# A change to a kernel

A Trainium2 kernel in raw Bass. Each change is traced through the code before it is run; then its result is given, and at the end why.

## The inputs

From the reference program:

~~~python
kernel_name = 'mk_decoder_preln_d2_seqx_r8_f08f6e'
~~~

The reference program's inputs, by name, type and shape:

~~~text
x: float32 [8, 128, 128]
ctx_768: float32 [8, 77, 96]
L0_attn_Wq: float32 [128, 1024]
L0_attn_Wkv: float32 [128, 2048]
L0_attn_Wo: float32 [1024, 128]
L0_attn_bo: float32 [128]
L0_attn_rel_emb: float32 [32, 16]
L0_xattn_Wq: float32 [128, 128]
L0_xattn_bq: float32 [128]
L0_xattn_Wk: float32 [96, 128]
L0_xattn_bk: float32 [128]
L0_xattn_Wv: float32 [96, 128]
L0_xattn_bv: float32 [128]
L0_xattn_Wo: float32 [128, 128]
L0_xattn_bo: float32 [128]
L0_ffn_gate_w: float32 [16, 128]
L0_ffn_expert_bias: float32 [16]
L0_ffn_w_gate: float32 [16, 128, 128]
L0_ffn_w_up: float32 [16, 128, 128]
L0_ffn_w_down: float32 [16, 128, 128]
L0_ffn_shared_gate_w: float32 [128, 128]
L0_ffn_shared_up_w: float32 [128, 128]
L0_ffn_shared_down_w: float32 [128, 128]
L1_attn_Wqkv: float32 [128, 384]
L1_attn_bqkv: float32 [384]
L1_attn_Wout: float32 [128, 128]
L1_attn_bout: float32 [128]
L1_attn_gamma: float32 [128]
L1_attn_beta: float32 [128]
L1_attn_W1: float32 [128, 512]
L1_attn_b1: float32 [512]
L1_attn_W2: float32 [512, 128]
L1_attn_b2: float32 [128]
L1_xattn_Wq: float32 [128, 128]
L1_xattn_bq: float32 [128]
L1_xattn_Wk: float32 [96, 128]
L1_xattn_bk: float32 [128]
L1_xattn_Wv: float32 [96, 128]
L1_xattn_bv: float32 [128]
L1_xattn_Wo: float32 [128, 128]
L1_xattn_bo: float32 [128]
L1_ffn_Wg: float32 [128, 8]
L1_ffn_W1: float32 [8, 128, 512]
L1_ffn_b1: float32 [8, 512]
L1_ffn_W2: float32 [8, 512, 128]
L1_ffn_b2: float32 [8, 128]
~~~

## The kernel

This version passes the check below. Parts that the changes do not touch are left out, as marked.

~~~python
from contextlib import ExitStack
import numpy as np
import concourse.bass as bass
from concourse import mybir
F32 = mybir.dt.float32
BF16 = mybir.dt.bfloat16
F32R = mybir.dt.float32r
ALU = mybir.AluOpType
ACT = mybir.ActivationFunctionType
AX = mybir.AxisListType.X
P = 128
B = 8
T = B * P
PAIRS = B // 2
PT2 = 2 * P
H = 16
# ... lines 17 to 19 left out
CKV = 96
# ... lines 21 to 30 left out
NG = 4
HG = 4
# ... lines 33 to 38 left out
def shape_constants():
# ... lines 40 to 42 left out
    for _, rows, h0, nh in BLOCKS:
# ... lines 44 to 48 left out
        assert at == rows
# ... lines 50 to 66 left out
def program(nc, a, out, scratch, spread0):
    ctx = ExitStack()
    def tools(stack, tag):
        def sb(name, shape, dt=F32):
            return stack.enter_context(nc.sbuf_tensor(f"{tag}{name}", shape, dt))
        def ps(name, shape=(P, 512), dt=F32):
            return stack.enter_context(nc.psum_tensor(f"{tag}{name}", list(shape), dt))
        def sem(name):
            return stack.enter_context(nc.semaphore(f"{tag}{name}"))
        return sb, ps, sem
    sb, _, gsem = tools(ctx, "")
    x_all = sb("x_all", [P, B, P])
    xn_all = sb("xn_all", [P, B, P])
    xnT_all = sb("xnT_all", [P, T])
    consts = sb("consts", [P, 2 * P + 2 * H + E1 + HG])
    ident = consts[:, 0:P]
    earlier_f = consts[:, P:2 * P]
    head_of = consts[:, 2 * P:2 * P + H]
    own = consts[:, 2 * P + H:2 * P + 2 * H]
    rank = consts[:, 2 * P + 2 * H:2 * P + 2 * H + E1]
    head_in_group = consts[:, 2 * P + 2 * H + E1:]
    rows = sb("rows", [P, 8, P])
    bo_a0, bo_x0, bout_a1, b2_a1, gamma, beta, bo_x1 = (rows[:, k, :] for k in range(7))
    cols = sb("cols", [P, 16])
# ... lines 91 to 108 left out
    eps_pow = sb("eps_pow", [P, B])
# ... lines 110 to 113 left out
    stats_done, mv_done, rstd_done, normed, turn_done, copied = (
        gsem(s) for s in ("ln_stats", "ln_mv", "ln_rstd", "ln_normed", "ln_turned", "ln_copied"))
    norms = [0]
# ... lines 117 to 121 left out
    def norm_vector(dve, n):
        for h in range(2):
            half = slice(HB * h, HB * h + HB)
            for b in range(HB * h, HB * h + HB):
                dve.bn_stats(stats[:, b, :], x_all[:, b, :]).then_inc(stats_done, 1)
            for b in range(HB * h, HB * h + HB):
                dve.wait_ge(stats_done, B * n + b + 1)
                dve.bn_aggr(mv[:, b, :], stats[:, b, :]).then_inc(mv_done, 1)
            dve.wait_ge(mv_done, (B + 2) * n + (HB + 1) * h + HB)
            dve.tensor_scalar(var[:, half], mv[:, half, 1], LN_EPS, None, ALU.add).then_inc(mv_done, 1)
        for b in range(B):
            dve.wait_ge(rstd_done, 2 * n + b // HB + 1)
            dve.tensor_scalar(xn_all[:, b, :], x_all[:, b, :], mv[:, b, 0:1], rstd[:, b:b + 1],
                              ALU.subtract, ALU.mult).then_inc(normed, 1)
    def norm_gpsimd(pool, n):
        for h in range(2):
            half = slice(HB * h, HB * h + HB)
            pool.wait_ge(mv_done, (B + 2) * n + (HB + 1) * (h + 1))
            pool.tensor_tensor(rstd[:, half], var[:, half], eps_pow[:, half], ALU.pow).then_inc(rstd_done, 1)
    def norm_tensor(pe, n, turned, half=None):
        for b in range(B) if half is None else range(HB * half, HB * half + HB):
            pe.wait_ge(normed, B * n + b + 1)
            pe.transpose(turned[b // 4][:, P * (b % 4):P * (b % 4) + P], xn_all[:, b, :], ident).then_inc(turn_done, 1)
    def norm_scalar(act, n, turned, half=None):
# ... lines 146 to 174 stand in the diff
            sb, ps, sem = tools(st, "su_")
            bv = [sb(f"bv{l}", [NKV, P]) for l in range(2)]
            hot = sb("hot", [32, 2 * P])
            rel = sb("rel", [32, H])
            relT = sb("relT", [H, 2 * P])
            reversed0 = sb("reversed0", [P, H, P])
            ctxT = sb("ctxT", [CKV, B * NKV])
            wk = sb("wk", [CKV, 2, P])
            wv = sb("wv", [CKV, 2 * P])
            p_rel = ps("p_rel", (H, 2 * P))
            p_k = [ps(f"p_k{j}") for j in range(4)]
            p_v = [ps(f"p_v{j}", (NKV, 2, 2 * P)) for j in range(2)]
            ld_rel, ld_ctx, ld_x, ld_bias, ld_bv = (sem(n) for n in ("ld_rel", "ld_ctx", "ld_x", "ld_bias", "ld_bv"))
            rel_mm, rel_out, rel_dram, bias_out = (sem(n) for n in ("rel_mm", "rel_out", "rel_dram", "bias_out"))
            k_mm, k_out, v_mm, v_out, ones_set, eps_set = (
                sem(n) for n in ("k_mm", "k_out", "v_mm", "v_out", "ones_set", "eps_set"))
            block = st.enter_context(nc.Block())
            @block.sync
            def _(sp):
                sp.dma_start(rel[:, :], a["L0_attn_rel_emb"]).then_inc(ld_rel, 16)
                sp.dma_start(hot[:, :], a["hot"]).then_inc(ld_rel, 16)
                sp.dma_start(x_all[:, :, :], a["x"].rearrange("b t d -> t b d")).then_inc(ld_x, 16)
# ... lines 197 to 213 left out
                for k, name in enumerate(("L0_attn_bo", "L0_xattn_bo", "L1_attn_bout", "L1_attn_b2", "L1_attn_gamma",
                                          "L1_attn_beta", "L1_xattn_bo")):
                    sp.dma_start(rows[:, k, :], a[name].rearrange("(o n) -> o n", o=1).to_broadcast([P, P])).then_inc(ld_rest, 16)
# ... lines 217 to 220 left out
            def _(act):
                act.dma_start(ctxT[:, :], a["ctxT"]).then_inc(ld_ctx, 16)
                for l, tag in ((0, "L0_xattn_"), (1, "L1_xattn_")):
                    act.dma_start(wk[:, l, :], a[tag + "Wk"]).then_inc(ld_ctx, 16)
                    act.dma_start(wv[:, P * l:P * l + P], a[tag + "Wv"]).then_inc(ld_ctx, 16)
                act.dma_start(consts[:, :], a["consts"]).then_inc(ld_ctx, 16)
                act.dma_start(cols[:, :], a["cols"]).then_inc(ld_ctx, 16)
                act.wait_ge(rel_mm, 1)
                act.activation(relT[:, :], p_rel[:, :], ACT.Copy).then_inc(rel_out, 1)
                act.wait_ge(ld_ctx, 16 * 7)
                for l in range(2):
                    for j in range(2):
                        act.wait_ge(k_mm, 2 * l + j + 1)
                        act.activation(ctx_kT[l][:, 4 * j:4 * j + 4, :], p_k[2 * l + j][:, 0:4 * NKV], ACT.Identity,
                                       bias=cols[:, 3 * l + 1:3 * l + 2]).then_inc(k_out, 1)
                act.wait_ge(ld_bias, 16)
                act.activation(bias0[:, :, :], free(reversed0[:, 0, P - 1:P], [[P, H], [-1, P]]),
                               ACT.Copy).then_inc(bias_out, 1)
                norm_scalar(act, 0, [k[:, :] for k in p_k[2:4]])
            @block.tensor
            def _(pe):
                pe.wait_ge(ld_rel, 32)
                pe.matmul(p_rel[:, :], rel[:, :], hot[:, :], start=True, stop=True).then_inc(rel_mm, 1)
                pe.wait_ge(ld_ctx, 16 * 7)
                for l in range(2):
                    for j in range(2):
                        pe.matmul(p_k[2 * l + j][:, 0:4 * NKV], wk[:, l, :], ctxT[:, 4 * NKV * j:4 * NKV * (j + 1)],
                                  start=True, stop=True).then_inc(k_mm, 1)
                for b in range(B):
                    if b >= 4 and b % 2 == 0:
                        pe.wait_ge(v_out, b - 2)
                    pe.matmul(p_v[(b // 2) % 2][:, b % 2, :], ctxT[:, NKV * b:NKV * b + NKV], wv[:, :],
                              start=True, stop=True).then_inc(v_mm, 1)
                pe.wait_ge(k_out, 4)
                norm_tensor(pe, 0, [k[:, :] for k in p_k[2:4]])
            @block.vector
            def _(dve):
                for l in range(2):
                    dve.memset(vx[l][:, :, :, DH], 1.0).then_inc(ones_set, 1)
                dve.wait_ge(ld_x, 16)
                norm_vector(dve, 0)
                dve.wait_ge(ld_bv, 32)
                for c in range(PAIRS):
                    dve.wait_ge(v_mm, 2 * c + 2)
                    for l in range(2):
                        src = p_v[c % 2][:, :, P * l:P * l + P].rearrange("p b (h d) -> p b h d", d=DH)
                        dve.tensor_tensor(vx[l][:, 2 * c:2 * c + 2, :, 0:DH], src,
                                          free(bv[l][:, :], [[0, 2], [DH, H], [1, DH]]), ALU.add).then_inc(v_out, 1)
            @block.gpsimd
            def _(pool):
                pool.memset(eps_pow[:, :], -0.5).then_inc(eps_set, 1)
                pool.wait_ge(eps_set, 1)
                norm_gpsimd(pool, 0)
    def attention0(bias0, w0):
# ... lines 275 to 277 left out
        with ExitStack() as st:
            sb, ps, sem = tools(st, "a0_")
# ... lines 280 to 294 left out
            fb = [ps(f"fill{j}") for j in range(2)]
            sbk = [ps(f"score{j}", (P, NG, P)) for j in range(2)]
            tb = [ps(f"turn{j}", (P, NG, P)) for j in range(2)]
            ob = [ps(f"pv{j}", (P, NG, P)) for j in range(2)]
            names = ("xs_ready", "zeros_set", "fill_done", "fill_out", "scores_done", "biased", "max_done", "shifted",
                     "exp_done", "turn_done", "turned_out", "pv_done", "recip_done", "normed", "oT_done", "oT_act",
                     "oT_dve", "y_done", "y_free", "kblk_done", "ld", "cast", "one_set", "landed0", "landed1")
            S = {n: sem(n) for n in names}
            block = st.enter_context(nc.Block())
# ... lines 304 to 312 left out
            def _(pe):
                pe.wait_ge(ld_w, 32)
                def body(i, last):
                    def fill(k):
                        hg, what = divmod(k, 3)
                        hg %= 4
                        if k >= 2:
                            pe.wait_ge(S["fill_out"], (16 * i if i is not None else 0) + fills_out(k - 2))
# ... lines 321 to 332 left out
                    if i is None:
# ... lines 334 to 338 left out
                    for n in range(G + 2):
# ... lines 340 to 351 left out
                        if 1 <= n <= G:
# ... lines 353 to 356 left out
                            for h in range(NG):
                                mm = pe.transpose(tb[g % 2][:, h, :], p[g % 2][:, h, :], ident)
# ... lines 359 to 400 left out
            def _(act):
                def body(i, last):
                    def fill_out(k):
                        hg, what = divmod(k, 3)
                        act.wait_ge(S["fill_done"], (FILLS * i if i is not None else 0) + k + 1)
# ... lines 406 to 420 left out
                    if i is None:
                        act.activation(xs[:, :], xnT_all[:, 0:PT2], ACT.Copy).then_inc(S["xs_ready"], 1)
# ... lines 423 to 426 left out
                    for n in range(G + 1):
# ... lines 428 to 430 left out
                        if n >= 1:
# ... lines 432 to 435 left out
                            act.activation(pT[g % 2][:, :, :], tb[g % 2][:, :, :], ACT.Copy).then_inc(S["turned_out"], 1)
# ... lines 437 to 443 left out
                        if n == 6 and not last:
                            act.activation(xs[:, :], xnT_all[:, bass.ds(PT2 * i + PT2, PT2)],
# ... lines 446 to 456 left out
            def _(dve):
# ... lines 458 to 460 left out
                with dve.Fori(0, PAIRS, 1) as i:
# ... lines 462 to 492 left out
                    xp = x_all[:, bass.ds(2 * i, 2), :]
                    dve.tensor_tensor(xp, xp, y[:, :, :], ALU.add).then_inc(x_done, 1)
            @block.sync
            def _(sp):
                sp.dma_start(pick_f[:, :], a["pick"]).then_inc(S["ld"], 16)
                sp.dma_start(gate_w[:, :], a["gate_wT"]).then_inc(S["ld"], 16)
                sp.dma_start(ebias[:, :], a["L0_ffn_expert_bias"].rearrange("(o n) -> o n", o=1).to_broadcast(
                    [P, E0])).then_inc(S["ld"], 16)
                sp.dma_start(wg[:, :], a["L1_ffn_Wg"]).then_inc(S["ld"], 16)
                sp.dma_start(b2[:, :], a["L1_ffn_b2"]).then_inc(S["ld"], 16)
                for e in range(E0 + 1):
                    if e >= 2:
                        sp.wait_ge(we_split, 2 * (e - 1))
                    sp.dma_start(raw[e % 2][:, :], a["experts0"][e].rearrange("p k m -> p (k m)")).then_inc(
                        S[f"landed{e % 2}"], 16)
                sp.wait_ge(S["ld"], 80)
            @block.gpsimd
            def _(pool):
                pool.memset(one[:, :], 1.0).then_inc(S["one_set"], 1)
                for l in range(2):
                    for b in range(B):
                        pool.tensor_tensor(kblk[l][:, b, :].rearrange("p (h k) -> p h k", h=HG),
                                           free(ctx_kT[l][:, b, :], [[0, HG], [1, NKV]]),
                                           free(head_in_group, [[1, HG], [0, NKV]]),
                                           ALU.mult).then_inc(S["kblk_done"], 1)
                pool.memset(ones[:, :], 1.0).then_inc(S["cast"], 1)
                pool.tensor_copy(earlier[:, :], earlier_f).then_inc(S["cast"], 1)
                pool.tensor_copy(ident_bf[:, :], ident).then_inc(S["cast"], 1)
                pool.wait_ge(S["ld"], 80)
                pool.tensor_copy(pick[:, :, :].rearrange("p e m -> p (e m)"), pick_f[:, :]).then_inc(S["cast"], 1)
                pool.wait_ge(S["one_set"], 1)
                for e in range(E0 + 1):
                    hi, lo = (k[:, e, :, :].rearrange("p k m -> p (k m)") for k in (we_hi, we_lo))
                    pool.wait_ge(S[f"landed{e % 2}"], 16 * (e // 2 + 1))
                    pool.tensor_tensor(hi, raw[e % 2][:, :], free(one[:, :], [[0, 3 * P]]), ALU.mult).then_inc(we_split, 1)
                    pool.wait_ge(we_split, 2 * e + 1)
                    pool.tensor_tensor(lo, raw[e % 2][:, :], hi.bitcast(F32), ALU.subtract).then_inc(we_split, 1)
    def cross_attention(l, loads=None):
# ... lines 531 to 534 left out
        with ExitStack() as st:
            sb, ps, sem = tools(st, f"x{l}_")
# ... lines 537 to 545 left out
            sbk = [ps(f"score{j}", (P, 2, 512)) for j in range(2)]
            tb = ps("turn", (P, 2, 512))
            ob = ps("pv", (P, 4 * P))
            bk = ps("back", (P, 4 * P))
            back = bk[:, :].rearrange("p (h c) -> p h c", c=32)
            norms[0] += 1
            norm = norms[0]
            turned = [tb[:, j, :] for j in range(2)]
# ... lines 554 to 566 left out
            block = st.enter_context(nc.Block())
# ... lines 568 to 572 left out
            if loads is not None:
                @block.sync
                def _(sp):
                    loads(sp)
            @block.tensor
            def _(pe):
                for j in range(2):
                    norm_tensor(pe, norm, turned, half=j)
                    pe.wait_ge(copied, 2 * norm + j + 1)
                    pe.matmul(sbk[j][:, 0, :], wqx[l][:, :], xnT_all[:, 512 * j:512 * j + 512], start=True,
                              stop=True).then_inc(S["q_done"], 1)
                pe.wait_ge(S["pv_zeroed"], since["pv_zeroed"] + 1)
                for n in range(2 * SLOTS + 5):
                    b = batch_at(n, 7)
                    if b is not None:
# ... lines 588 to 608 left out
                    if not odd and 0 <= k < SLOTS:
# ... lines 610 to 615 left out
                        if k >= 2:
                            pe.wait_ge(S["xn_done"], since["xn_done"] + k - 1)
                            mm = pe.transpose(bk[:, P:2 * P], xn_all[:, k - 2, :], ident)
# ... lines 619 to 632 left out
                    if 0 <= k < STEPS:
# ... lines 634 to 636 left out
                        for u in range(2):
                            for j in range(HG):
                                mm = pe.transpose(tb[0:NKV, u, P * j:P * j + P], p[k % 2][:, u, j, :], ident)
                        mm.then_inc(S["turn_done"], 1)
                    b = batch_at(n, 4)
                    if b is not None:
# ... lines 643 to 651 left out
            def _(act):
                act.preload_act_table(ACT.Exp)
                for j in range(2):
                    norm_scalar(act, norm, turned, half=j)
                    act.wait_ge(S["q_done"], since["q_done"] + j + 1)
                    act.activation(q[:, 512 * j:512 * j + 512], sbk[j][:, 0, :], ACT.Identity,
                                   bias=cols[:, 3 * l:3 * l + 1]).then_inc(S["q_out"], 1)
                for n in range(2 * SLOTS + 5):
                    k, odd = divmod(n - 6, 2)
                    if not odd and 0 <= k < SLOTS:
# ... lines 662 to 666 left out
                        if k >= 2:
                            act.activation(xnT_all[:, P * (k - 2):P * (k - 1)], bk[:, P:2 * P],
                                           ACT.Copy).then_inc(S["xT_out"], 1)
                    b = batch_at(n, 3)
                    if b is not None:
# ... lines 672 to 676 left out
                    if 0 <= k < STEPS:
# ... lines 678 to 680 left out
                        act.activation(pT[k % 2][:, :, :], tb[0:NKV, :, :], ACT.Copy).then_inc(S["turned_out"], 1)
# ... lines 682 to 688 left out
            def _(dve):
                norm_vector(dve, norm)
                dve.memset(ob[:, :], 0.0).then_inc(S["pv_zeroed"], 1)
                for n in range(2 * B + 8):
# ... lines 693 to 703 left out
                    if b is not None:
                        dve.wait_ge(S["y_done"], since["y_done"] + b + 1)
                        dve.wait_ge(S["with_bias"], since["with_bias"] + 1)
                        dve.tensor_tensor(x_all[:, b, :], sbk[n % 2][:, 0, SPARE:SPARE + P], x_all[:, b, :],
                                          ALU.add).then_inc(S["x_out"], 1)
                    b = batch_at(n, 8)
                    if b is not None:
                        dve.wait_ge(S["x_out"], since["x_out"] + b + 1)
                        dve.bn_stats(stats[:, b, :], x_all[:, b, :]).then_inc(S["stats_done"], 1)
# ... lines 713 to 721 left out
                    if b is not None:
# ... lines 723 to 728 left out
                    if b is not None:
# ... lines 730 to 737 left out
            def _(pool):
                norm_gpsimd(pool, norm)
                pool.wait_ge(normed, B * (norm + 1))
                pool.tensor_tensor(x_all[:, :, :], x_all[:, :, :], free(bo, [[0, B], [1, P]]),
                                   ALU.add).then_inc(S["with_bias"], 1)
                for n in range(2 * B + 8):
                    maxima = free(m[n % 2][:, 0, 0:1], [[HG, 2], [1, HG], [0, NKV]])
                    if l == 0 and n < STEPS:
                        pool.wait_ge(S["max_done"], since["max_done"] + n + 1)
                        pool.tensor_tensor(s[n % 2][:, :, :, :], s[n % 2][:, :, :, :], maxima,
                                           ALU.subtract).then_inc(S["shifted"], 1)
                    b = batch_at(n, 8)
                    if b is not None:
                        pool.wait_ge(S["var_done"], since["var_done"] + b + 1)
                        pool.tensor_tensor(rstd[:, b:b + 1], var[:, b:b + 1], eps_pow[:, b:b + 1],
                                           ALU.pow).then_inc(S["rstd_done"], 1)
                        pool.wait_ge(S["rstd_done"], since["rstd_done"] + b + 1)
                        pool.tensor_scalar(xn_all[:, b, :], x_all[:, b, :], mv[:, b, 0:1], rstd[:, b:b + 1],
                                           ALU.subtract, ALU.mult).then_inc(S["xn_done"], 1)
    def store():
        with ExitStack() as st:
            _, _, sem = tools(st, "st_")
            stored = sem("stored")
            block = st.enter_context(nc.Block())
            @block.sync
            def _(sp):
                sp.dma_start(out.rearrange("b t d -> t b d"), x_all[:, :, :]).then_inc(stored, 16)
                sp.wait_ge(stored, 16)
    with ctx:
        with ExitStack() as early:
            sb0, _, _ = tools(early, "w0_")
            bias0 = sb0("bias", [P, H, P])
            w0 = (sb0("wq", [P, H * DH0]), sb0("wkv", [P, 2 * H * DH0]), sb0("wo", [P, 8, P]))
            setup_and_bias(bias0, w0)
# ... lines 772 to 778 stand in the diff
    left, n = comb, before
    for k in range(3):
        part = parts[:, :, 32 * k:32 * k + experts]
        dve.tensor_copy(part, left).then_inc(split, 1)
        n += 1
        dve.wait_ge(split, n)
        if k < 2:
            dve.tensor_tensor(rest[:, :, 0:experts], left, part, ALU.subtract).then_inc(split, 1)
            n += 1
            dve.wait_ge(split, n)
            left = rest[:, :, 0:experts]
def mixture0(nc, tools, spread, x_all, xnT_all, consts, tables, w_hi, w_lo, w_split):
    ident = consts[:, 0:P]
    _, _, _, _, gate_w, ebias, _, _, _, routing = tables
    HALF = T // 2
    HB = B // 2
    SHARED = E0
    UNITS = [(SHARED, 0), (SHARED, 1)] + [(e, half) for half in range(2) for e in range(E0)]
    ROUTED = 2
    N = len(UNITS)
# ... lines 799 to 801 left out
    with ExitStack() as st:
        sb, ps, sem = tools(st, "e0_")
# ... lines 804 to 813 left out
        gb = [ps(f"gate{j}") for j in range(2)]
        ub = [ps(f"up{j}") for j in range(3)]
        yb = [ps(f"y{j}") for j in range(2)]
        rb = ps("route")
# ... lines 818 to 820 left out
        S = {n: sem(n) for n in names} | routing
        block = st.enter_context(nc.Block())
# ... lines 823 to 825 left out
        def _(sp):
            for half in range(2):
                part = slice(HALF * half, HALF * half + HALF)
                sp.wait_ge(S["wT_ready"], half + 1)
                sp.dma_start(spread[:, part], wT[:, part]).then_inc(S["spread_out"], 16)
                sp.wait_ge(S["spread_out"], 16 * (half + 1))
                for u in range(N):
                    e, of = UNITS[u]
                    if e == SHARED or of != half:
                        continue
                    k = routed(u)
                    if k >= NC:
                        sp.wait_ge(S["weighted"], k - NC + 1)
                    sp.dma_start(c[k % NC][:, :], spread[e:e + 1, part].to_broadcast([P, HALF])).then_inc(
                        S[f"c_landed{k % NC}"], 16)
        @block.tensor
        def _(pe):
# ... lines 843 to 877 left out
            for b in range(B):
                mm = pe.matmul(logits[:, b, :], xnT_all[:, P * b:P * b + P], gate_w[:, :], start=True, stop=True)
# ... lines 880 to 894 left out
        def _(act):
# ... lines 896 to 909 left out
            for half in range(2):
                part = slice(HALF * half, HALF * half + HALF)
                act.activation(x_hi[:, part], xnT_all[:, part], ACT.Copy).then_inc(S["x_hi_done"], 1)
# ... lines 913 to 929 left out
        def _(pool):
            for u in range(ROUTED, N):
                k = routed(u)
                pool.wait_ge(S["gated"], u + 1)
                pool.wait_ge(S[f"c_landed{k % NC}"], 16 * (k // NC + 1))
                if k >= 2:
                    pool.wait_ge(S["made"], u - 1)
                pool.tensor_tensor(gc[k % 2][:, :], g[u % 2][:, :], c[k % NC][:, :], ALU.mult).then_inc(S["weighted"], 1)
        @block.vector
        def _(dve):
            for half in range(2):
                part = slice(HALF * half, HALF * half + HALF)
                dve.wait_ge(S["x_hi_done"], half + 1)
                dve.tensor_tensor(x_lo[:, part], xnT_all[:, part], x_hi[:, part].bitcast(F32),
# ... lines 944 to 972 left out
                    by = gc[routed(u) % 2]
                dve.tensor_tensor(h[u % 2][:, :], ub[u % 3][:, :], by[:, :], ALU.mult).then_inc(S["made"], 1)
            def low_part(u):
                dve.wait_ge(S["hi_done"], u + 1)
                if u >= 2:
                    dve.wait_ge(S["y_done"], u - 1)
                dve.tensor_tensor(h_lo[u % 2][:, :], h[u % 2][:, :], h_hi[u % 2][:, :].bitcast(F32),
                                  ALU.subtract).then_inc(S["lo_done"], 1)
            def add_out(half):
                dve.wait_ge(S["turn_done"], half + 1)
                xp = x_all[:, HB * half:HB * half + HB, :]
                dve.tensor_tensor(xp, rb[:, :].rearrange("p (b d) -> p b d", d=P), xp, ALU.add).then_inc(S["added"], 1)
            dve.wait_ge(S["scored"], 1)
            route(0)
            for u in range(N):
                values(u)
                low_part(u)
                if u == 1:
                    route(1)
# ... lines 992 to 998 stand in the diff
    own = consts[:, 2 * P + H:2 * P + 2 * H]
    SC = float(DH) ** -0.5
    NF = FF // P
    SPLIT = 512
    GROUPS = [[c for c in CLASSES if c[3] < SPLIT], [c for c in CLASSES if c[3] >= SPLIT]]
    GBLOCKS = [[k for k in BLOCKS if k[0] < SPLIT], [k for k in BLOCKS if k[0] >= SPLIT]]
    WIDTH = [SPLIT, KEYCOLS - SPLIT]
    VALUES = [(0, 0, 2, 1, 1, 128, None), (0, 2, 4, 2, 2, 64, 0), (0, 6, 4, 4, 4, 32, 128), (0, 10, 4, 4, 8, 16, 256),
              (64, 14, 2, 2, 16, 8, 320)]
    XK = 336
    NGP = 4
    NSH = 2 * len(CLASSES)
    NTO = 6
    EVAC, TURN, PV, NORM = 1, 2, 3, 4
    HB = B // 2
    HT = HB * P
    def shifts(n):
        return len(CLASSES) * ((n + 1) // 2) + len(GROUPS[0]) * ((n + 1) % 2)
    def turns(n):
        return 3 * ((n + 1) // 2) + (n + 1) % 2
    with ExitStack() as top:
        sb, _, top_sem = tools(top, "a1_")
# ... lines 1021 to 1029 left out
        kb = keys_or_relu[:, :].rearrange("p (b k) -> p b k", b=B)
        vm = sb("vm", [P, B, H, DH + 1])
        s = [sb(f"s{j}", [P, SPLIT]) for j in range(4)]
        p = [sb(f"p{j}", [P, SPLIT]) for j in range(4)]
        pT = [sb(f"pT{j}", [P, 4, P]) for j in range(2)]
        m = sb("m", [P, 2, H])
        r = sb("r", [P, 2, H])
        o = sb("o", [P, B, P])
        oT = sb("oT", [P, T])
        y = sb("y", [P, B, P])
        hh = sb("hh", [P, B, P])
        hT = oT
        rl = keys_or_relu[:, 0:NF * T].rearrange("p (f t) -> p f t", f=NF)
        st6 = sb("st6", [P, B, 6])
        mv = sb("mv", [P, B, 2])
        var = sb("var", [P, B])
        rstd = sb("rstd", [P, B])
        ld = top_sem("ld")
        def loads(sp):
            sp.dma_start(wqkv[:, :], a["L1_attn_Wqkv"]).then_inc(ld, 16)
# ... lines 1050 to 1062 stand in the diff
                     "up_done", "relu_done", "down_done")
            S = {n: sem(n) for n in names}
            block = st.enter_context(nc.Block())
            def pairs(engine, lag, body):
                body(0, True, range(NGP))
                with engine.Fori(1, PAIRS, 1) as i:
                    body(i, False, range(NGP))
# ... lines 1070 to 1079 stand in the diff
                for h in range(2):
                    pe.wait_ge(S["xk_ready"], 4 * h + 4)
                    for b in range(HB * h, HB * h + HB):
                        for row, h0, nh, reps, _, keys, at in VALUES:
                            lhs = xnT_all[:, P * b:P * b + P] if at is None else xk[:, b, at:at + reps * keys]
                            mm = pe.matmul(tb[h][row:row + reps * keys, b % HB, DH * h0:DH * (h0 + nh)], lhs,
                                           wqkv[:, 2 * P + DH * h0:2 * P + DH * (h0 + nh)], start=True, stop=True)
                    mm.then_inc(S["v_done"], 1)
                def body(i, first, steps):
                    last = isinstance(i, int) and i == PAIRS
                    for n in steps:
                        if not last:
                            b, g = divmod(n, 2)
                            pe.wait_ge(S["kb_done"], NSH * i + shifts(n))
                            if g == 0:
                                pe.wait_ge(S["q_ready"], 2 * i + b + 1)
                            if not first:
                                pe.wait_ge(S["shifted"], NSH * i + shifts(n - 4))
                            else:
                                pe.wait_ge(S["qk_out"], 4)
# ... lines 1100 to 1103 left out
                        if here(first, last, k):
# ... lines 1105 to 1110 left out
                            for j, (col, n_rows, _, _) in enumerate(GBLOCKS[g]):
                                at = col - SPLIT * g
                                mm = pe.transpose(tb[g][0:n_rows, j, :], p[k % 4][:, at:at + n_rows], ident)
# ... lines 1114 to 1131 left out
                              wout[:, :], start=True, stop=True).then_inc(S["y_done"], 1)
                for h in range(2):
                    pe.wait_ge(S["h_ready"], h + 1)
                    for b in range(HB * h, HB * h + HB):
                        mm = pe.transpose(tb[h][:, b % HB, :], hh[:, b, :], ident)
                    mm.then_inc(S["hT_done"], 1)
                    pe.wait_ge(S["hT_out"], h + 1)
                    for f in range(NF):
                        if h == 1:
                            pe.wait_ge(S["relu_done"], f + 1)
                        pe.matmul(sbk[f][:, :], w1[:, P * f:P * f + P], hT[:, HT * h:HT * h + HT],
                                  start=True, stop=True).then_inc(S["up_done"], 1)
                for h in range(2):
                    for b in range(HB * h, HB * h + HB):
                        for f in range(NF):
                            pe.wait_ge(S["relu_done"], NF * h + f + 1)
                            mm = pe.matmul(pv[h][:, P * (b % HB):P * (b % HB) + P], rl[:, f, P * b:P * b + P], w2[:, f, :],
                                           start=(f == 0), stop=(f == NF - 1))
                    mm.then_inc(S["down_done"], 1)
            @block.scalar
# ... lines 1152 to 1157 stand in the diff
                                       ACT.Copy).then_inc(S["xk_ready"], 1)
                    for k, j in enumerate((1, 0)):
                        act.wait_ge(S["qk_done"], 2 * h + k + 1)
                        act.activation((q, kk)[j][:, HT * h:HT * h + HT], sbk[2 * h + j][:, :], ACT.Identity,
                                       bias=cols[:, 6 + j:7 + j]).then_inc(S["qk_out"], 1)
                act.wait_ge(S["qk_out"], 4)
                act.wait_ge(S["vm_set"], 3)
                act.activation(qs[0][:, :], q[:, 0:P], ACT.Copy).then_inc(S["q_ready"], 1)
                def body(i, first, steps):
                    last = isinstance(i, int) and i == PAIRS
                    for n in steps:
                        if not last:
                            b, g = divmod(n, 2)
                            if g == 0:
                                act.wait_ge(S["scores_done"], NGP * i + n + 1)
                                act.activation(qs[1 - b][:, :], q[:, bass.ds(PT2 * i + P * (b + 1), P)],
                                               ACT.Copy).then_inc(S["q_ready"], 1)
                            act.wait_ge(S["shifted"], NSH * i + shifts(n))
                            if not first:
                                act.wait_ge(S["turn_done"], NGP * i + n - 3)
# ... lines 1178 to 1180 left out
                        if here(first, last, k):
                            g = k % 2
                            act.wait_ge(S["turn_done"], NGP * i + k + 1)
                            if not first or k >= 2:
                                act.wait_ge(S["pv_done"], NGP * i + k - 1)
                            if g == 0:
                                act.activation(pT[0][:, :, :], tb[0][:, :, :], ACT.Copy).then_inc(S["turned_out"], 1)
                            else:
                                for j, (_, n_rows, _, _) in enumerate(GBLOCKS[1]):
                                    act.activation(pT[1][0:n_rows, j, :], tb[1][0:n_rows, j, :],
                                                   ACT.Copy).then_inc(S["turned_out"], 1)
                pairs(act, EVAC, body)
                for h in range(2):
                    act.wait_ge(S["oT_done"], HB * (h + 1))
                    act.activation(oT[:, HT * h:HT * h + HT], sbk[h][:, :], ACT.Identity,
                                   bias=cols[:, 8:9]).then_inc(S["oT_out"], 1)
                for h in range(2):
                    act.wait_ge(S["hT_done"], h + 1)
                    act.wait_ge(S["y_done"], B)
                    act.activation(hT[:, HT * h:HT * h + HT], tb[h][:, :, :], ACT.Copy).then_inc(S["hT_out"], 1)
                    for f in range(NF):
                        act.wait_ge(S["up_done"], NF * h + f + 1)
                        act.activation(rl[:, f, HT * h:HT * h + HT], sbk[f][:, :], ACT.Relu,
# ... lines 1204 to 1209 stand in the diff
                        keys = P // stride
                        dst = free(kb[:, bass.ds(b, 1), col:col + nh * keys], [[keys, nh], [1, keys]])
                        pool.tensor_tensor(dst, free(kk[:, bass.ds(P * b, P)], [[0, nh], [stride, keys]]),
                                           free(head_of[:, h0:h0 + nh], [[1, nh], [0, keys]]),
                                           ALU.mult).then_inc(S["kb_done"], 1)
                for k in range(4):
                    h = slice(HB * (k % 2), HB * (k % 2) + HB)
                    pool.wait_ge(S["var_ready"], k + 1)
# ... lines 1218 to 1223 stand in the diff
                dve.tensor_copy(vm[:, :, :, DH], free(own, [[0, B], [1, H]])).then_inc(S["vm_set"], 1)
                for h in range(2):
                    dve.wait_ge(S["v_done"], h + 1)
                    for r0, r1, h0, h1 in ((0, P, 0, 10), (0, 64, 10, 14), (64, 80, 14, 16)):
                        src = tb[h][r0:r1, :, DH * h0:DH * h1].rearrange("p b (h d) -> p b h d", d=DH)
                        dve.tensor_tensor(vm[r0:r1, HB * h:HB * h + HB, h0:h1, 0:DH], src,
                                          free(own[r0:r1, h0:h1], [[0, HB], [1, h1 - h0], [0, DH]]),
                                          ALU.mult).then_inc(S["v_out"], 1)
                def body(i, first, steps):
                    last = isinstance(i, int) and i == PAIRS
                    for n in steps:
                        if not last:
                            b, g = divmod(n, 2)
                            before = shifts(n - 1)
                            dve.wait_ge(S["scores_done"], NGP * i + n + 1)
                            for h0, nh, stride, col in GROUPS[g]:
                                keys, c0 = P // stride, col - SPLIT * g
                                dve.tensor_reduce(m[:, b, h0:h0 + nh],
                                                  free(sbk[n][:, c0:c0 + nh * keys], [[keys, nh], [1, keys]]),
                                                  AX, ALU.max).then_inc(S["max_done"], 1)
# ... lines 1244 to 1279 left out
                ys, hs, xs, ns = halves(y), halves(hh), halves(x_all), halves(xn_all)
# ... lines 1281 to 1296 left out
def mixture1(nc, a, tools, cross_attention, x_all, xn_all, xnT_all, consts, tables):
    ident = consts[:, 0:P]
    rank = consts[:, 2 * P + 2 * H:2 * P + 2 * H + E1]
    pick, ident_bf, earlier, ones, _, _, wg, b2, x_done, routing = tables
    NF = FF // P
    with ExitStack() as top:
        sb, _, top_sem = tools(top, "m1_")
# ... lines 1304 to 1326 left out
        def loads(sp):
            for e in range(2):
                load(sp, e, e)
                load_bias(sp, e, e)
        cross_attention(1, loads)
        HALF = T // 2
        with ExitStack() as st:
            sb, ps, sem = tools(st, "e1_")
# ... lines 1335 to 1342 left out
            hb = [ps(f"h{j}") for j in range(4)]
            cb = [ps(f"weight{j}") for j in range(2)]
            yb = [ps(f"y{j}") for j in range(2)]
            lb, pos1, pos2 = (k[:, 0:B * E1].rearrange("p (b e) -> p b e", b=B) for k in (cb[0], cb[1], yb[1]))
            turned = cb[0][0:CKV, :].bitcast(BF16)
# ... lines 1348 to 1350 left out
            block = st.enter_context(nc.Block())
            UNITS = 2 * E1
            @block.sync
            def _(sp):
                sp.wait_ge(S["y_done"], 1)
                with sp.Fori(1, E1 // 2, 1) as i:
                    for j in range(2):
                        sp.wait_ge(S["w2_split"], 2 * (2 * i + j - 1))
                        load(sp, j, 2 * i + j)
                        sp.wait_ge(S["y_done"], 4 * i + 2 * (j - 1))
                        load_bias(sp, j, 2 * i + j)
            @block.tensor
            def _(pe):
# ... lines 1364 to 1394 left out
                for b in range(B):
                    mm = pe.matmul(lb[:, b, :], xnT_all[:, P * b:P * b + P], wg[:, :], start=True, stop=True)
# ... lines 1397 to 1407 left out
                for pos, mine in ((pos1, mbf1), (pos2, mbf2)):
                    pe.matmul(pos, earlier[:, :], mine[:, :, :], start=True, stop=False)
                    if pos is pos2:
# ... lines 1411 to 1418 left out
                for b in range(B):
                    mm = pe.transpose(turned[:, P * b:P * b + P], parts[:, b, :], ident_bf[:, :])
# ... lines 1421 to 1440 left out
            def _(act):
# ... lines 1442 to 1464 left out
                for k in range(2):
                    part = slice(HALF * k, HALF * k + HALF)
                    act.activation(x_hi[:, part], xnT_all[:, part], ACT.Copy).then_inc(S["x_hi_done"], 1)
# ... lines 1468 to 1473 left out
                act.activation(wT[:, :], turned, ACT.Copy).then_inc(S["wT_ready"], 1)
# ... lines 1475 to 1483 left out
            def _(pool):
                pool.memset(parts[:, :, :], 0.0).then_inc(S["zeroed"], 1)
                pool.memset(acc[:, :, :], 0.0).then_inc(S["zeroed"], 1)
                pool.memset(one[:, :], 1.0).then_inc(S["zeroed"], 1)
                pool.wait_ge(S["zeroed"], 3)
                def split(hi, lo, full, done, count):
                    pool.tensor_tensor(hi, full, free(one[:, :], [[0, FF]]), ALU.mult).then_inc(done, 1)
                    pool.wait_ge(done, 2 * count + 1)
                    pool.tensor_tensor(lo, full, hi.bitcast(F32), ALU.subtract).then_inc(done, 1)
                def split_expert(e, j, lot, first):
                    pool.wait_ge(landed[j], 32 * (lot + 1))
                    if not first:
                        pool.wait_ge(S["h_done"], 2 * NF * (e - 1))
                    split(w1_hi[j][:, :], w1_lo[j][:, :], w1[j][:, :], S["w1_split"], e)
                    if not first:
                        pool.wait_ge(S["y_done"], 2 * (e - 1))
                    split(*(k[j][:, :, :].rearrange("p f d -> p (f d)") for k in (w2_hi, w2_lo, w2)), S["w2_split"], e)
                for j in range(2):
                    split_expert(j, j, 0, True)
                with pool.Fori(1, E1 // 2, 1) as i:
                    for j in range(2):
                        split_expert(2 * i + j, j, i, False)
            @block.vector
            def _(dve):
                for k in range(2):
                    part = slice(HALF * k, HALF * k + HALF)
                    dve.wait_ge(S["x_hi_done"], k + 3)
                    dve.tensor_tensor(x_lo[:, part], xnT_all[:, part], x_hi[:, part].bitcast(F32),
# ... lines 1512 to 1584 left out
                for half in range(2):
                    dve.wait_ge(S["turn_done"], half + 1)
                    xp = x_all[:, 4 * half:4 * half + 4, :]
# ... lines 1588 to 1594 left out
def kernel(**inputs):
# ... lines 1596 to 1607 left out
    arrays["cols"] = np.ascontiguousarray(np.concatenate(
        [np.stack([g[n] for n in names]), g["L1_attn_bqkv"].reshape(3, P), g["L1_attn_b1"].reshape(4, P), pad]).T)
    arrays["consts"], arrays["hot"], arrays["pick"] = shape_constants()
# ... lines 1611 to 1619 left out
~~~

## The check

Each version is built for the chip and then run in the instruction-level simulator with its race detector on. The run must end, and the outputs must be finite and agree with the reference within bounds. A version can fail by a data race, a semaphore race, a deadlock, NaN or inf, wrong values, a read of memory that it has not written, or a refusal by the build. The simulator fills memory that was never written with NaN and refuses most reads of bytes that still belong to an earlier tile.

## Change 1, to the kernel above

~~~diff
--- before.py
+++ after.py
@@ -146,29 +146,13 @@
         for j in range(2) if half is None else (half,):
             act.wait_ge(turn_done, B * n + 4 * j + 4)
             act.activation(xnT_all[:, 512 * j:512 * j + 512], turned[j], ACT.Copy).then_inc(copied, 1)
-    def layer_norm(tag, loads=None):
-        with ExitStack() as st:
-            _, ps, _ = tools(st, tag)
-            turned = [ps(f"turned{j}")[:, :] for j in range(2)]
-            norms[0] += 1
-            n = norms[0]
-            block = st.enter_context(nc.Block())
-            if loads is not None:
-                @block.sync
-                def _(sp):
-                    loads(sp)
-            @block.vector
-            def _(dve):
-                norm_vector(dve, n)
-            @block.gpsimd
-            def _(pool):
-                norm_gpsimd(pool, n)
-            @block.tensor
-            def _(pe):
-                norm_tensor(pe, n, turned)
-            @block.scalar
-            def _(act):
-                norm_scalar(act, n, turned)
+    def ahead():
+        norms[0] += 1
+        n = norms[0]
+        engines = {"vector": lambda dve: norm_vector(dve, n), "gpsimd": lambda pool: norm_gpsimd(pool, n),
+                   "tensor": lambda pe, turned, half: norm_tensor(pe, n, turned, half),
+                   "scalar": lambda act, turned, half: norm_scalar(act, n, turned, half)}
+        return engines, lambda half: (copied, 2 * n + half + 1)
     def setup_and_bias(bias0, w0):
         wq, wkv, wo = w0
         with ExitStack() as st:
@@ -772,7 +756,7 @@
             attention0(bias0, w0)
         cross_attention(0)
         mixture0(nc, tools, spread0, x_all, xnT_all, consts, tables, we_hi, we_lo, we_split)
-        attention1(nc, a, tools, layer_norm, x_all, xn_all, xnT_all, consts, rows, cols, eps_pow)
+        attention1(nc, a, tools, ahead, x_all, xn_all, xnT_all, consts, rows, cols, eps_pow)
         mixture1(nc, a, tools, cross_attention, x_all, xn_all, xnT_all, consts, tables)
         store()
 def split_weights(dve, comb, experts, parts, rest, split, before=0):
@@ -992,7 +976,7 @@
                 if u == LAST_OF[0] + LAG + 2:
                     add_out(0)
             add_out(1)
-def attention1(nc, a, tools, layer_norm, x_all, xn_all, xnT_all, consts, rows, cols, eps_pow):
+def attention1(nc, a, tools, ahead, x_all, xn_all, xnT_all, consts, rows, cols, eps_pow):
     bout, b2, gamma, beta = (rows[:, k, :] for k in (2, 3, 4, 5))
     ident = consts[:, 0:P]
     head_of = consts[:, 2 * P:2 * P + H]
@@ -1050,13 +1034,14 @@
             sp.dma_start(wout[:, :], a["L1_attn_Wout"]).then_inc(ld, 16)
             sp.dma_start(w1[:, :], a["L1_attn_W1"]).then_inc(ld, 16)
             sp.dma_start(w2[:, :, :], a["L1_attn_W2"].rearrange("(f p) d -> p f d", p=P)).then_inc(ld, 16)
-        layer_norm("n3_", loads)
         with ExitStack() as st:
             _, ps, sem = tools(st, "b1_")
             sbk = [ps(f"score{j}") for j in range(4)]
             tb = [ps(f"turn{j}", (P, 4, P)) for j in range(2)]
             pv = [ps(f"pv{j}") for j in range(2)]
             ob = [k[:, 0:H * (DH + 1)].rearrange("p (h d) -> p h d", h=H) for k in pv]
+            norm_ahead, copied = ahead()
+            turned = [k[:, :, :].rearrange("p c t -> p (c t)") for k in tb]
             names = ("vm_set", "xk_ready", "qk_done", "qk_out", "q_ready", "v_done", "v_out", "kb_done", "scores_done",
                      "max_done", "shifted", "exp_done", "turn_done", "turned_out", "pv_done", "recip_done", "normed",
                      "oT_done", "oT_out", "y_done", "step", "var_ready", "rstd_ready", "h_ready", "hT_done", "hT_out",
@@ -1070,10 +1055,16 @@
                 body(PAIRS, False, range(lag))
             def here(first, last, g):
                 return (not first or g >= 0) and (not last or g < 0)
+            @block.sync
+            def _(sp):
+                loads(sp)
             @block.tensor
             def _(pe):
-                pe.wait_ge(ld, 64)
                 for h in range(2):
+                    norm_ahead["tensor"](pe, turned, h)
+                    if h == 0:
+                        pe.wait_ge(ld, 64)
+                    pe.wait_ge(*copied(h))
                     for j in (1, 0):
                         pe.matmul(sbk[2 * h + j][:, :], wqkv[:, P * j:P * j + P], xnT_all[:, HT * h:HT * h + HT],
                                   start=True, stop=True).then_inc(S["qk_done"], 1)
@@ -1152,6 +1143,8 @@
             def _(act):
                 act.preload_act_table(ACT.Exp)
                 for h in range(2):
+                    norm_ahead["scalar"](act, turned, h)
+                    act.wait_ge(*copied(h))
                     for _, _, _, reps, stride, keys, at in VALUES[1:]:
                         act.activation(free(xk[:, HB * h, at:at + 1], [[XK, HB], [keys, reps], [1, keys]]),
                                        free(xnT_all[:, HT * h:HT * h + 1], [[P, HB], [0, reps], [stride, keys]]),
@@ -1204,6 +1197,7 @@
                                        bias=cols[:, 9 + f:10 + f]).then_inc(S["relu_done"], 1)
             @block.gpsimd
             def _(pool):
+                norm_ahead["gpsimd"](pool)
                 pool.wait_ge(S["qk_out"], 4)
                 with pool.Fori(0, B, 1) as b:
                     for h0, nh, stride, col in CLASSES:
@@ -1218,6 +1212,7 @@
                     pool.tensor_tensor(rstd[:, h], var[:, h], eps_pow[:, h], ALU.pow).then_inc(S["rstd_ready"], 1)
             @block.vector
             def _(dve):
+                norm_ahead["vector"](dve)
                 dve.memset(q[:, T:T + P], 0.0).then_inc(S["vm_set"], 1)
                 dve.memset(vm[:, :, :, :], 0.0).then_inc(S["vm_set"], 1)
                 dve.wait_ge(S["vm_set"], 2)
~~~

### Trace

1. Hunks in order.
 - Hunk 1: `layer_norm`, with its own block and two PSUM tiles `turned{j}`, goes; `ahead()` bumps `norms[0]` and returns four engine functions plus a lambda giving `(copied, 2 * n + half + 1)`.
 - Hunks 2 and 3: the argument `layer_norm` becomes `ahead` at the call and in the signature of `attention1`.
 - Hunk 4: the call `layer_norm("n3_", loads)` goes; `turned` becomes views of `tb[0]`, `tb[1]`.
 - Hunk 5: `loads(sp)` runs on sync in the main block; PE gets the transposes, a later `ld` wait and a `copied` wait.
 - Hunk 6: ACT gets the copies to `xnT_all` and a `copied` wait.
 - Hunks 7 and 8: GpSimd gets the rstd power; VectorE gets statistics and normalisation ahead of its memsets.

2. Counter numbering. Setup uses norm 0. `cross_attention(0)` raises `norms[0]` to 1. `ahead()` raises it to 2, just as `layer_norm` did, and `cross_attention(1)` then takes 3. With n = 2 the bases are `normed` 16, `turn_done` 16, `copied` 4, `rstd_done` 4, `mv_done` 20 and `stats_done` 16. Each earlier norm left B, B, 2, 2, B + 2 and B, so two norms give exactly these. The lambdas hold the local `n`, not the list, so the later bump cannot alter them.

3. Is the moved norm free of deadlock? VectorE: four `bn_stats`, then `bn_aggr` after `stats_done` 17..20, then mv_done reaches 24 and the var op makes it 25. GpSimd waits for 20 + 5 = 25, writes rstd, and `rstd_done` becomes 5. The second half needs mv 29 for the var op and 30 for GpSimd, giving `rstd_done` 6. VectorE then waits 4 + 0 + 1 = 5 for b = 0..3 and 6 for b = 4..7. `normed` climbs from 17 to 24. In GpSimd's stream these two powers precede `pool.wait_ge(S["qk_out"], 4)`, so nothing in front of them depends on PE.

4. PE and ACT interleaving. PE with h = 0 waits `normed` 17..20 and transposes into `tb[0]`, `turn_done` 20. It then waits `ld` 64 and `copied` 5. ACT waits `turn_done` 16 + 4 = 20, copies `turned[0]`, `copied` 5, waits 5, makes the four xk pieces, then waits `qk_done` 1. PE issues qk matmuls j = 1, 0, giving 1 and 2, and moves to h = 1: `normed` 21..24, transposes into `tb[1]`, `turn_done` 24. ACT evacuates both sbk banks, waits 24, copies, `copied` 6. PE waits 6 and issues two more, `qk_done` 4. Each wait between PE and ACT is met by an earlier item of the other engine; there is no cycle.

5. Weights. `loads` issues wqkv, wout, w1 and w2, four DMAs of 16, so 64 means all have landed in full. The first PE instruction to read wqkv is the qk matmul, behind `pe.wait_ge(ld, 64)`. The transposes in front of it read only `xn_all` and `ident`. w1, w2 and wout are read later on PE, behind the same wait. The previous block issued these DMAs without a wait, so no removed wait protected them.

6. Could the transposes and the V matmuls collide in `tb`? Both write `tb[h]`; between them ACT reads it. The V matmuls come after the whole qk loop, hence after `copied` 6, and also behind `xk_ready` 4 and 8. ACT's reads of both banks have therefore completed. The V matmuls use `start=True`, each a single matmul, so bits left by the transposes do not make them accumulate.

7. Bank conflicts during the overlap: ACT reads `tb[0]` while PE waits for `copied` 5. Afterwards PE writes sbk[1], sbk[0] and `tb[1]` while ACT reads sbk[1] or sbk[0] after `qk_done`. ACT touches sbk[1] after count 1 while PE writes sbk[0]; these are separate (P, 512) fp32 tiles of 2 KiB, one bank each. The Trainium skill on PSUM puts the collision at bank and quadrant, so different banks run together. PSUM holds 4 + 2 + 2 = 8 banks, with no new tile.

8. `xnT_all` reads. Removing the old block removes its closing boundary, so each reader in this block needs an order of its own. PE reads columns 0..511 behind `copied` 5 and the other half behind 6; the V matmuls read all of it after 6. ACT's xk pieces read ACT's own copy, and `act.wait_ge(*copied(h))` waits for its completion. The write of columns 512..1023 is disjoint from the first-half reads. Every reader printed is covered.

9. `xn_all` and `x_all`. VectorE writes `xn_all` and later uses `halves(xn_all)` and `halves(x_all)`; those uses are left out. Before them stands `dve.wait_ge(S["v_done"], h + 1)`, raised by PE after waiting on `normed` 24 and `copied` 6. So the writes of `xn_all`, and the VectorE reads of `x_all` feeding them, have finished, and so have PE's transposes, which read `xn_all` before `copied` could rise. A late overwrite is ordered too.

10. Name and buffer clashes. `mv`, `var` and `rstd` inside `attention1` are its own tiles with prefix `a1_`; the closures use the outer ones. The outer `normed` is `ln_normed`, while `S["normed"]` carries `b1_`. `copied` in `attention1` is the lambda, and `wait_ge(*copied(h))` expands to a semaphore and a value. Lines between 1281 and 1296 are unseen and carry no judgement here.

11. Shapes. `k[:, :, :].rearrange("p c t -> p (c t)")` on (P, 4, P) merges contiguous dims to [128, 512]; `norm_tensor` slices 128 columns at 0, 128, 256 and 384, and `norm_scalar` copies 512 columns. Both are fp32, and GpSimd touches only SBUF tiles.

12. New neighbours. VectorE's memsets of q's columns T..T+P and of vm now follow the norm and share no bytes with it. ACT's first q write covers columns below T, and `act.wait_ge(S["vm_set"], 3)` still precedes use of the pad. `mixture0` ends its block before any of this starts, as it did for the old norm.

13. Weighing: no fault follows from the printed lines. The riskiest new access is the reuse of `tb` by the V matmuls after the norm transposes, closed by `pe.wait_ge(*copied(h))`; the ACT reads of `xnT_all` close with the matching wait. The expected result is a pass, with the left-out tail of VectorE as the remaining doubt.

Verdict before the run: it passes the check (chance of passing: 90 in 100).

### Result

The version passed the check. It also gave the right result on a Trainium2 chip.

## Why change 1 passed

A near version failed with a data race:

~~~text
RaceCondition: Single-core race (core 0)
READ(xnT_all) without proper synchronization with prior op WRITE(xnT_all) which is Activation instruction #291, but this READ is only synchronized with Activation instructions through #290.
Prior Instruction I-3852 : ACT Activation wait:S[ln_turned]>=20 out=[dt.float32@xnT_all_set:[[1024, 128], [1, 512]]] in=[dt.float32@b1_turn0_set:[[512, 128], [1, 512]], 0, 1, 0] func=ActivationFunctionType.Copy  update:S[ln_copied]++1
[cut]
~~~

From that version to this one:

~~~diff
--- before.py
+++ after.py
@@ -1145,4 +1145,5 @@
                 for h in range(2):
                     norm_ahead["scalar"](act, turned, h)
+                    act.wait_ge(*copied(h))
                     for _, _, _, reps, stride, keys, at in VALUES[1:]:
                         act.activation(free(xk[:, HB * h, at:at + 1], [[XK, HB], [keys, reps], [1, keys]]),
~~~

The easiest place to break is ScalarE reading its own fresh output. In the old form a separate block did the norm, and its end stood between the copy into `xnT_all` and the xk copies. Now `norm_ahead["scalar"](act, turned, h)` writes 512 columns of `xnT_all`, and the next ScalarE instructions read them through `free(xnT_all[:, HT * h:HT * h + 1], ...)`. Only `act.wait_ge(*copied(h))` stands between: `copied` 5 for h = 0 and 6 for h = 1.

The near version lacks exactly that line. Its message names the write: I-3852, waiting `S[ln_turned]>=20` (16 + 4, so h = 0), reading `b1_turn0` and raising `ln_copied`. The read is synchronized only through Activation #290, one short of the write, #291. The message does not name the reader; it is likely the first xk copy, since the PE reads wait on `copied` in both versions.

The deciding rule, that queue order on one engine does not cover a read after a write, is shown by the message together with the repair, whose only added line is a ScalarE wait. The Trainium skill's VectorE page supports it: a same-engine read after write without a semaphore came back stale on trn2, also for a ScalarE accumulator output used as the next operation's `scale`. This exact ScalarE pair is not run on a chip without the wait.

The trace in hindsight. The forecast was right. Step 8 decided it: it named ACT's xk reads of ACT's own copy and the wait that closes them, which is what the near version lacks. Recounted: `mv_done` 25 and 30, `rstd_done` 5 and 6, `turn_done` 20 and 24, `copied` 5 and 6, `xk_ready` 4 and 8, `ld` 64 and eight PSUM banks all hold. Step 13 ranks the `tb` reuse first and the ACT reads second; the near run shows a failure only for the second, and a version without the PE wait is not run. Step 10 leaves VectorE's unprinted tail open, and step 9 rests partly on uses in left-out lines; the pass settles both for the checker, and the chip run gave the right result.

To carry over. When a change merges a block into the next one, list each read that the removed block boundary had ordered, same-engine reads of fresh output included, and find a completion wait for each.
